# A change to a kernel

A Trainium2 kernel in raw Bass. Each change is traced through the code before it is run; then its result is given, and at the end why.

## The inputs

The reference program's inputs, by name, type and shape:

~~~text
L0_attn_x: float32 [4, 512, 128]
L0_attn_qkv_w: float32 [384, 128]
L0_attn_qkv_b: float32 [384]
L0_attn_proj_w: float32 [128, 128]
L0_attn_proj_b: float32 [128]
L0_ffn_w_gate: int32 [384, 128]
L0_ffn_w_up: int32 [384, 128]
L0_ffn_w_down: int32 [128, 384]
L1_attn_Wq: float32 [128, 128]
L1_attn_bq: float32 [128]
L1_attn_Wk: float32 [128, 128]
L1_attn_bk: float32 [128]
L1_attn_Wv: float32 [128, 128]
L1_attn_bv: float32 [128]
L1_attn_Wo: float32 [128, 128]
L1_attn_bo: float32 [128]
L1_attn_src_blocks: int32 [3]
L1_attn_tgt_blocks: int32 [3]
L1_ffn_gate_w: float32 [8, 128]
L1_ffn_gate_proj_w: float32 [8, 256, 128]
L1_ffn_up_proj_w: float32 [8, 256, 128]
L1_ffn_down_proj_w: float32 [8, 128, 256]
~~~

## The kernel

This version passes the check below. Parts that the changes do not touch are left out, as marked.

~~~python
from contextlib import ExitStack
import concourse.bass as bass
from concourse import mybir
F32 = mybir.dt.float32
BF16 = mybir.dt.bfloat16
I32 = mybir.dt.int32
ALU = mybir.AluOpType
ACT = mybir.ActivationFunctionType
AX_X = mybir.AxisListType.X
P = 128
EPS = 1e-5
MASKED = -1e30
def build(nc, x, wq, wk, wv, bq, bk, bv, wo, bo, wg_T, wu_T, wd_T, src_blocks, tgt_blocks, router_T, eg_T, eu_T,
          ed_T, out):
    B, S, D = x.shape
    H, HD = 16, 8
    NT = S // P
    U = 2 * B
    HID = wg_T.shape[1]
    HB = HID // P
    E, EH = eg_T.shape[1], eg_T.shape[2]
    EB = EH // P
    T = B * S
    CAP = int(1.25 * T / E)
    NB = S // 64
    QSCALE = HD ** -0.5
    NSRC = src_blocks.shape[0]
    PLACES = 2 * CAP
    JE = PLACES // P
    N_PLACES = E * PLACES
    ROW = D + 2
    HALF = PLACES // 2
    PROD_ROWS, MASK_ROW, M_ROW, ROWS = 48, 48, 56, 59
    SLOTS = (((0, 3, 1), (2, 5, 1)), ((3, 6, 2), (1, 6, 4)), ((4, 5, 1), (0, 1, 1)))
    z_dram = [[nc.dram_tensor(f"z{i}_{side}", (6, P, S), BF16, kind="Internal").ap() for side in range(2)]
              for i in range(2)]
    x_places = nc.dram_tensor("x_places", (N_PLACES + 2 * T, ROW), F32, kind="Internal").ap()
    y_tokens = nc.dram_tensor("y_tokens", (2 * T + N_PLACES, D), F32, kind="Internal").ap()
    with ExitStack() as ctx:
        def sb(name, shape, dt=F32):
            return ctx.enter_context(nc.sbuf_tensor(name, shape, dt))
        def sem(name):
            return ctx.enter_context(nc.semaphore(name))
        ident = sb("ident", [P, P])
# ... lines 45 to 47 left out
        zero_rows = sb("zero_rows", [NB, S], BF16)
        key_rows = sb("key_rows", [NB + 3, S], BF16)
# ... lines 50 to 81 left out
        part = [sb(f"part{i}", [P, 2, S], BF16) for i in range(3)]
        qk_f = sb("qk_f", [P, 2, S])
        QO = [sb(f"QO{i}", [P, H // 2, S], BF16) for i in range(3)]
        KO = [sb(f"KO{i}", [P, H // 2, S], BF16) for i in range(3)]
        Vp = [sb(f"Vp{i}", [P, NT, H, 32]) for i in range(2)]
        PT = sb("PT", [P, 4, 2, S])
# ... lines 88 to 96 left out
        h_all = sb("h_all", [P, 2 * EB * PLACES])
        h0_T = h_all[:, 0:HB * S].rearrange("p (i t) -> p i t", t=S)
        h1_T = h_all[:].rearrange("p (n i t) -> p n i t", n=2, i=EB)
        places = [sb(f"places{i}", [P, JE, D]) for i in range(2)]
        meta = sb("meta", [P, E, JE, 2])
        places_T = [sb(f"places_T{i}", [P, PLACES]) for i in range(2)]
        y_sb = [sb(f"y_sb{i}", [P, JE, D]) for i in range(2)]
        zero_f = sb("zero_f", [P, ROW])
        empty = sb("empty", [P, E * JE, 2])
        warm = sb("warm", [P, NT])
        neg_one = sb("neg_one", [P, NT])
        before = sb("before", [P, E, E], BF16)
# ... lines 109 to 128 left out
        ps = ctx.enter_context(nc.psum_tensor("ps", [P, 8, 512], F32))
        def ps_bf(bank):
            return ps[:, bank, :].bitcast(BF16)
        PV_BANK, SIDE = 6, 7
        first_loaded = sem("first_loaded")
        proj_loaded = sem("proj_loaded")
        ffn_loaded = sem("ffn_loaded")
        emptied = sem("emptied")
        empty_ready = sem("empty_ready")
        loaded = sem("loaded")
        x_loaded = [sem(f"x_loaded{b}") for b in range(B)]
        zeros = sem("zeros")
        consts = sem("consts")
        rows_set = sem("rows_set")
        cleared = sem("cleared")
        warmed = sem("warmed")
        first_ready = sem("first_ready")
        ready = sem("ready")
        pool_setup = sem("pool_setup")
# ... lines 148 to 158 left out
        xnT_ready = sem("xnT_ready")
        qk_ps = sem("qk_ps")
        qk_f_ready = sem("qk_f_ready")
        rest_ready = sem("rest_ready")
        part_ready = sem("part_ready")
        z_written = sem("z_written")
        first_rows = sem("first_rows")
        qk_rows = [sem(f"qk_rows{i}") for i in range(3)]
        v_ps = sem("v_ps")
        v_read = sem("v_read")
# ... lines 169 to 196 left out
        places_in = [sem(f"places_in{i}") for i in range(2)]
        places_ps = sem("places_ps")
        places_ready = sem("places_ready")
# ... lines 200 to 212 left out
        place_ready = sem("place_ready")
        route_links = sem("route_links")
        SLOTS_U = 16
        Z_WRITES, M_DMAS = 6, 2
        PAIRS_U, LEAD = 32, 24
        N_PAIRS = PAIRS_U * U
        EXPERTS_FROM = 4
        def layer(u):
            return u // B
        def seq(u):
            return u % B
# ... lines 224 to 229 left out
        def reads_of(u):
            return 16 * sum(4 if layer(v) == 0 else 32 for v in range(u % 3, u + 1, 3))
# ... lines 232 to 261 left out
        def pair_of(kind, n):
            return turn[kind, n] % 3
        def take_pair(pe, kind, n):
# ... lines 265 to 270 left out
            return i % 3
        def across(pair, a, z):
            return ps[:, 2 * pair:2 * pair + 2, :].rearrange("p k n -> p (k n)")[:, a:z]
        def empty_places(sp):
            sp.wait_ge(empty_ready, 2)
            dst = x_places[0:N_PLACES].rearrange("(e p j) d -> p e j d", p=P, j=JE)
            for e in range(E):
                sp.dma_start(dst[:, e, :, 0:D], zero_f[:, 0:D].unsqueeze(1).to_broadcast([P, JE, D])).then_inc(emptied, 16)
                sp.dma_start(dst[:, e, :, D:ROW], empty[:, e * JE:(e + 1) * JE, :]).then_inc(emptied, 16)
            for k in range(2):
                sp.dma_start(y_tokens[k * T:(k + 1) * T].rearrange("(p n) d -> p n d", p=P),
                             zero_f[:, 0:D].unsqueeze(1).to_broadcast([P, T // P, D])).then_inc(emptied, 16)
        N_EMPTIED = 16 * (2 * E + 2)
        def load_places(sp, e):
            if e == 0:
                sp.wait_ge(scattered, 16 * 2 * NT * B)
            if e >= 2:
                sp.wait_ge(places_ps, e - 1)
            src = x_places[e * PLACES:(e + 1) * PLACES].rearrange("(p j) d -> p j d", j=JE)
            sp.dma_start(places[e % 2][:], src[:, :, 0:D]).then_inc(places_in[e % 2], 16)
        def load_meta(sp):
            src = x_places[0:N_PLACES].rearrange("(e p j) d -> p e j d", p=P, j=JE)
            for e in range(E):
                sp.dma_start(meta[:, e], src[:, e, :, D:ROW]).then_inc(meta_in, 16)
        def results_of(pair):
            t = (Vp[0][:].rearrange("p k h f -> p (k h f)"), h_all[:])[pair]
# ... lines 297 to 312 left out
        def operand_writes(sp, p, side):
            if p >= 2 and side == 0:
                sp.wait_ge(qk_rows[(p - 2) % 3], reads_of(p - 2))
                if p == 2:
                    sp.wait_ge(first_rows, 16 * 4)
            for i in range(3):
                sp.wait_ge(part_ready, 6 * p + 3 * side + i + 1)
                a, z, step = SLOTS[i][side]
                dst = z_dram[p % 2][side].rearrange("s m t -> m s t")[:, a:z:step, :]
                n = len(range(a, z, step))
                sp.dma_start(dst, part[i][:, side, :].unsqueeze(1).to_broadcast([P, n, S])).then_inc(z_written, 16)
        def operand_reads_0(sp, p):
            sp.wait_ge(z_written, 16 * Z_WRITES * (p + 1))
            if p >= 3:
                sp.wait_ge(exp_done, 32 * (p - 2))
            src = [z_dram[p % 2][side].rearrange("s (d h) t -> (s d) h t", h=H) for side in range(2)]
            if p == 0:
                for a, landed in ((0, first_rows), (4, qk_rows[0])):
                    for half in range(2):
                        for side, t in ((0, QO), (1, KO)):
                            sp.dma_start(t[0][64 * half:64 * half + PROD_ROWS, a:a + 4],
                                         src[side][:, 8 * half + a:8 * half + a + 4, :]).then_inc(landed, 16)
            else:
                for half in range(2):
                    for side, t in ((0, QO), (1, KO)):
                        sp.dma_start(t[p % 3][64 * half:64 * half + PROD_ROWS],
                                     src[side][:, 8 * half:8 * half + 8, :]).then_inc(qk_rows[p % 3], 16)
        def operand_reads_1(sp, p, half):
            if half == 0:
                sp.wait_ge(z_written, 16 * Z_WRITES * (p + 1))
                sp.wait_ge(exp_done, 32 * (p - 2))
            for j in range(8):
                for side, t in ((0, QO), (1, KO)):
                    rows = t[p % 3][64 * half:64 * half + PROD_ROWS, j, :]
                    src = z_dram[p % 2][side].rearrange("s (d c) (h t) -> h (s d) c t", c=H, t=32)[8 * half + j]
                    sp.dma_start(rows.rearrange("p (c t) -> p c t", c=H), src).then_inc(qk_rows[p % 3], 16)
            if p < B + 3:
                sp.wait_ge(mask_ready, 1)
                dst = QO[p % 3][64 * half + MASK_ROW:64 * half + MASK_ROW + NB]
                src = mask_q[:].rearrange("p c b t -> p (c b t)").unsqueeze(1).to_broadcast([NB, 8, S])
                sp.dma_start(dst, src).then_inc(mask_rows, 16)
        def max_rows(sp, u, a):
            sp.wait_ge(mT_ready, 2 * u + a + 1)
            for half in range(2):
                row = 64 * half + M_ROW
                sp.dma_start(QO[u % 3][row:row + 3, 4 * a:4 * a + 4, :],
                             mT[12 * half:12 * half + 12, a, :]).then_inc(m_rows[a], 16)
        def sync_unit(sp, u):
# ... lines 361 to 381 left out
                load_places(sp, 7)
            if p < U and layer(p) == 1:
                operand_reads_1(sp, p, 1)
            if u == 0:
                empty_places(sp)
        def deviation(pool, p):
            pool.wait_ge(mv_ready, p + 1)
            pool.tensor_tensor(var_eps[:], mv[:, :, 1], eps_t[:], ALU.add).then_inc(rstd_ready, 1)
            pool.wait_ge(rstd_ready, 2 * p + 1)
            if p >= 1:
                pool.wait_ge(xn_ready, p)
            pool.tensor_tensor(rstd[:], var_eps[:], neg_half[:], ALU.pow).then_inc(rstd_ready, 1)
        def normalize(eng, p):
            eng.wait_ge(rstd_ready, 2 * p + 2)
            if p >= 2:
                eng.wait_ge(xnT_ps, p - 1)
            if p >= B + 2:
                eng.wait_ge(scattered, 16 * 2 * NT * (p - 1 - B))
            for t in range(NT):
                last = eng.tensor_scalar(xe[p % 2][:, t, 0, 0:D], xs[p][:, t, :], mv[:, t, 0:1], rstd[:, t:t + 1],
                                         ALU.subtract, ALU.mult)
            last.then_inc(xn_ready, 1)
# ... lines 404 to 417 left out
        def send_results(pool, e):
            if e == 0:
                pool.wait_ge(meta_in, 16 * E)
            pool.wait_ge(y_copied, e + 1)
            for j in range(JE):
                pool.wait_ge(exp_done, 2 * result_slot(e) + 2 + j)
                pool.indirect_dma_start(out=y_tokens[:], out_offset=bass.IndirectOffsetOnAxis(
                    ap=meta[:].bitcast(I32)[:, e, j, 0:1], axis=0), in_=y_sb[e % 2][:, j, :],
                    in_offset=None).then_inc(y_sent[e % 2], 16)
        def parts(eng, p, side):
            base, k = 6 * p + 3 * side, 2 * p + side
            f = qk_f[:, side, :]
            eng.wait_ge(qk_f_ready, k + 1)
            if p >= 1:
                eng.wait_ge(z_written, 16 * Z_WRITES * p)
            eng.tensor_copy(part[0][:, side, :], f).then_inc(part_ready, 1)
            eng.wait_ge(part_ready, base + 1)
            eng.tensor_tensor(f, f, part[0][:, side, :], ALU.subtract).then_inc(rest_ready, 1)
            eng.wait_ge(rest_ready, k + 1)
            eng.tensor_copy(part[1][:, side, :], f).then_inc(part_ready, 1)
            eng.wait_ge(part_ready, base + 2)
            eng.tensor_tensor(part[2][:, side, :], f, part[1][:, side, :], ALU.subtract).then_inc(part_ready, 1)
        def split_max(pool, u, a):
            bt = 2 * u + a
            m, r = (v[:, a].rearrange("p t (h j) -> p t h j", h=2) for v in (mx, mr))
            q = mp[:, a]
            pool.wait_ge(max_read, PAIRS_U // 2 * (bt + 1))
            if bt >= 2:
                pool.wait_ge(mT_ps, bt - 1)
            pool.tensor_copy(q[:, :, :, 0, :], m).then_inc(m_chain, 1)
            pool.wait_ge(m_chain, 3 * bt + 1)
            pool.tensor_tensor(r, m, q[:, :, :, 0, :], ALU.subtract).then_inc(m_chain, 1)
            pool.wait_ge(m_chain, 3 * bt + 2)
            pool.tensor_copy(q[:, :, :, 1, :], r).then_inc(m_chain, 1)
            pool.wait_ge(m_chain, 3 * bt + 3)
            pool.tensor_tensor(q[:, :, :, 2, :], r, q[:, :, :, 1, :], ALU.subtract).then_inc(m_split, 1)
        def residual_base(pool, u):
            L = layer(u)
# ... lines 456 to 527 left out
        def pool_unit(pool, u, route, masks):
# ... lines 529 to 532 left out
            if spread:
                scatter(pool, n, (0, 1), u, 0)
            split_max(pool, u, 1)
            if u == 0:
                dequantize(pool)
                empty_setup_pool(pool)
            if u == 1:
                pool.wait_ge(loaded, N_LOAD)
                pool.wait_ge(consts, N_CONST)
                scale_q(pool, 1).then_inc(ready, 1)
                mask_table(pool, masks)
            if p < U:
                parts(pool, p, 0)
                if spread:
# ... lines 547 to 564 left out
                split_max(pool, n, 0)
            if u == U - 2:
                send_results(pool, 1)
            if f < U and layer(f) == 1:
                choose_experts(pool, f, route)
            if p == U - 1:
                scatter(pool, p, (1, 2, 3), u, 12)
# ... lines 572 to 576 left out
        def qk_mm(pe, p, side, bank):
            pe.wait_ge(xnT_ready, p + 1)
            w = (w_q, w_k)[side][layer(p)]
            pe.matmul(ps[:, bank, :], w[:], xnT[p % 4][:], start=True, stop=True).then_inc(qk_ps, 1)
# ... lines 581 to 592 left out
        def value_bias(pe):
            pe.wait_ge(proj_loaded, 16 * 3)
            pe.matmul(ps[:, PV_BANK, 0:D], b_v0[:].to_broadcast([P, P]), w_proj[0][:], start=True, stop=True).then_inc(
                v_bias_ps, 1)
        def max_mms(pe, q):
            u, m = q // PAIRS_U, q % PAIRS_U
            s, qt, jj = m // 8, m % 8 // 2, m % 2
            if m == 0:
                if u == 0:
                    pe.wait_ge(first_rows, 16 * 4)
                else:
                    pe.wait_ge(qk_rows[u % 3], reads_of(u))
                if B <= u < B + 3:
                    pe.wait_ge(mask_rows, 32 * (u - B + 1))
            if q == PAIRS_U // 2:
                pe.wait_ge(qk_rows[0], reads_of(0))
            pair = take_pair(pe, "max", q)
            rows = PROD_ROWS if layer(u) == 0 else M_ROW
            for half in range(2):
                mm = pe.matmul(ps[:, 2 * pair + half, :], rows_of(QO[u % 3], half, 2 * s + jj, rows, (qt, qt + 1)),
                               rows_of(KO[u % 3], half, 2 * s + jj, rows, (0, NT)), start=True, stop=True)
            mm.then_inc(max_ps, 1)
        def max_transposes(pe, u, a):
            pe.wait_ge(m_split, 2 * u + a + 1)
            for t in range(NT):
                last = pe.transpose(ps_bf(SIDE)[0:24, t * P:(t + 1) * P],
                                    mp[:, a, t].rearrange("p h i j -> p (h i j)"), ident_bf[:])
            last.then_inc(mT_ps, 1)
# ... lines 621 to 682 left out
        def out_mms(pe, u, tiles):
            L = layer(u)
# ... lines 685 to 760 left out
                        pe.wait_ge(lg_ready, seq(f) + 1)
                max_transposes(pe, n, 0)
        def tensor_unit(pe, u):
            pe.wait_ge(m_rows[0], 16 * M_DMAS * (u + 1))
            for slot in range(SLOTS_U):
                if slot == 8:
                    pe.wait_ge(m_rows[1], 16 * M_DMAS * (u + 1))
                maxima = pairs_at(u, slot)
                score_mms(pe, u, slot, 0)
# ... lines 770 to 797 left out
        def xnT_copy(act, p, bank):
            act.wait_ge(xnT_ps, p + 1)
            act.copy(xnT[p % 4][:], ps[:, bank, :]).then_inc(xnT_ready, 1)
        def qk_copy(act, p, side, bank):
            act.wait_ge(qk_ps, 2 * p + side + 1)
            if p >= 1:
                act.wait_ge(part_ready, 6 * (p - 1) + 3 * side + 3)
            act.activation(qk_f[:, side, :], ps[:, bank, :], ACT.Identity,
                           bias=(b_q, b_k)[side][layer(p)][:]).then_inc(qk_f_ready, 1)
        def maxima_copy(act, u, a):
            act.wait_ge(mT_ps, 2 * u + a + 1)
            if u >= 1:
                act.wait_ge(m_rows[a], 16 * M_DMAS * u)
            act.copy(mT[:, a, :], ps_bf(SIDE)[0:24, 0:S]).then_inc(mT_ready, 1)
        def exponential(act, e):
            act.wait_ge(st_ps, e + 1)
# ... lines 814 to 822 left out
        def half_tanh(act, L, g):
# ... lines 824 to 827 left out
            elif L == 1:
                act.wait_ge(h_ready[0], HB * B)
            act.activation(th[:, g % 2, 0:n], ps[:, 2 * pair_of(f"gate{L}", g), 0:n], ACT.Tanh, scale=0.5).then_inc(
                tanh_done[L], 1)
        def places_copy(act, e):
            act.wait_ge(places_ps, e + 1)
            if e >= 2:
                act.wait_ge(up_ps[1], 4 * (e - 1))
            act.copy(places_T[e % 2][:], across(pair_of("places", e), 0, PLACES)).then_inc(places_ready, 1)
        def result_copy(act, e):
            act.wait_ge(expert_ps, e + 1)
            if e == 0:
                act.wait_ge(meta_in, 16 * E)
            if e >= 2:
                act.wait_ge(y_sent[e % 2], 16 * JE * (e // 2))
            for j in range(JE):
                last = act.activation(y_sb[e % 2][:, j, :], across(pair_of("expert", e), j * P, (j + 1) * P),
# ... lines 845 to 903 left out
        def statistics(dve, p):
            if p < B:
                dve.wait_ge(x_loaded[p], 16)
            else:
                dve.wait_ge(unit_done, p - B + 1)
            for t in range(NT):
                last = dve.bn_stats(stats[:, t, :], xs[p][:, t, :])
            last.then_inc(stats_done, 1)
            dve.wait_ge(stats_done, p + 1)
            if p >= 1:
                dve.wait_ge(xn_ready, p)
            for t in range(NT):
                last = dve.bn_aggr(mv[:, t, :], stats[:, t, :])
            last.then_inc(mv_ready, 1)
        def read_v(dve, p, bank):
            dve.wait_ge(v_ps, p + 1)
            if p >= 2:
                dve.wait_ge(pv_done, SLOTS_U * (p - 1))
            if p == 0:
                dve.wait_ge(cleared, N_CLEARED)
            for c in range(2):
                cols = slice(HD * c, HD * c + HD)
                if layer(p) == 0:
# ... lines 927 to 938 left out
        def add_value_bias(dve):
            dve.wait_ge(v_bias_ps, 1)
            dve.tensor_tensor(b_proj[0][:], ps[:, PV_BANK, 0:D], b_proj[0][:], ALU.add).then_inc(v_bias_added, 1)
        def read_max(dve, q):
            u, m = q // PAIRS_U, q % PAIRS_U
            s, qt, jj = m // 8, m % 8 // 2, m % 2
            a = s // 2
            if m % 16 == 0 and u >= 1:
                dve.wait_ge(m_split, 2 * u + a - 1)
            pair = pair_of("max", q)
            col = 2 * (s % 2) + jj
            dve.wait_ge(max_ps, q + 1)
            dve.tensor_reduce(mx[:, a, qt, col:col + 5:4], ps[:, 2 * pair:2 * pair + 2, :], AX_X, ALU.max,
                              negate=True).then_inc(max_read, 1)
# ... lines 953 to 1045 left out
        proj_loads = [(b_v0[:], bv[0][:, None]), (w_proj[0][:], wo[0]),
                      (b_proj[0][:], bo[0][None, :].to_broadcast([P, D]))]
        ffn_loads = [(wg[:].bitcast(I32), wg_T), (wu[:].bitcast(I32), wu_T), (wd[:].bitcast(I32), wd_T.rearrange("(b p) d -> p b d", p=P))]
# ... lines 1049 to 1056 left out
        N_LOAD, N_FIRST = 16 * len(loads), 16 * len(first_loads)
        def load_x(sp, b):
            sp.dma_start(xs[b][:], x[b].rearrange("(t p) d -> p t d", p=P)).then_inc(x_loaded[b], 16)
        def first_setup_pool(pool):
            pool.memset(eps_t[:], EPS).then_inc(zeros, 1)
            pool.memset(neg_half[:], -0.5).then_inc(zeros, 1)
            pool.wait_ge(zeros, 2)
            for n, t in enumerate((ident, ident_bf)):
                pool.memset(t[:], 0.0).then_inc(consts, 1)
                pool.wait_ge(consts, 2 * n + 1)
                pool.affine_select(out=t[:], in_=t[:], compare_op=ALU.not_equal, fill=1.0, base=0,
                                   pattern=[[-1, P]], channel_multiplier=1).then_inc(consts, 1)
        def rows_setup_pool(pool):
            pool.memset(zero_rows[:], 0.0).then_inc(consts, 1)
            pool.memset(key_rows[:], 1.0).then_inc(consts, 1)
            pool.wait_ge(consts, N_IDENT + 2)
            pool.tensor_copy(key_rows[0:NB].rearrange("p (c b t) -> p c b t", c=H, b=NB),
                             ident[0:NB, 0:NB].unsqueeze(1).unsqueeze(3).to_broadcast([NB, H, NB, 4])).then_inc(
                                 consts, 1)
        N_IDENT, N_ROWS, N_CONST, N_CLEARED = 4, 7, 18, 6
        def values_setup_pool(pool):
            for v in Vp:
                pool.memset(v[:], 0.0).then_inc(cleared, 1)
            pool.wait_ge(cleared, 2)
            for v in Vp:
                for c in range(2):
                    pool.memset(v[:].rearrange("p t (ri c j) f -> p c (t ri) j f", c=2, j=2)[
                        :, c, :, :, 16 + c:17 + c], 1.0).then_inc(cleared, 1)
        def setup_pool(pool):
            pool.memset(ones_bf[:], 1.0).then_inc(pool_setup, 1)
            pool.memset(tri[:], 1.0).then_inc(consts, 1)
            pool.wait_ge(consts, N_ROWS + 1)
            pool.affine_select(out=tri[:], in_=tri[:], compare_op=ALU.is_ge, fill=0.0, base=0,
                               pattern=[[1, P]], channel_multiplier=-1).then_inc(consts, 1)
            pool.memset(neg_one[:], -1.0).then_inc(consts, 1)
            pool.memset(carry[:, 0, :], 0.0).then_inc(consts, 1)
            pool.memset(before[:], 1.0).then_inc(consts, 1)
            pool.wait_ge(consts, N_ROWS + 5)
            pool.affine_select(out=before[:], in_=before[:], compare_op=ALU.is_ge, fill=0.0, base=-1,
                               pattern=[[1, E], [-1, E]], channel_multiplier=0).then_inc(consts, 1)
            pool.iota(blk_q[:], pattern=[[1, NB]], base=0, channel_multiplier=0,
                      allow_small_or_imprecise_dtypes=True).then_inc(consts, 1)
            pool.iota(blk_k[:], pattern=[[0, NB]], base=0, channel_multiplier=1,
                      allow_small_or_imprecise_dtypes=True).then_inc(consts, 1)
            pool.iota(place_base[:], pattern=[[0, NT], [CAP, 2], [PLACES, E]], base=-1, channel_multiplier=0,
                      allow_small_or_imprecise_dtypes=True).then_inc(consts, 1)
            pool.iota(dest_0[:], pattern=[[P, NT], [T, 2]], base=0, channel_multiplier=1,
                      allow_small_or_imprecise_dtypes=True).then_inc(consts, 1)
            pool.iota(dump_0[:], pattern=[[P, NT], [T, 2]], base=N_PLACES, channel_multiplier=1,
                      allow_small_or_imprecise_dtypes=True).then_inc(consts, 1)
        def empty_setup_pool(pool):
            pool.memset(zero_f[:], 0.0).then_inc(empty_ready, 1)
            pool.memset(empty[:], 0.0).then_inc(pool_setup, 1)
            pool.wait_ge(pool_setup, 5)
            pool.iota(empty[:].bitcast(I32).rearrange("p (e j) c -> p e j c", j=JE)[:, :, :, 0],
                      pattern=[[PLACES, E], [1, JE]], base=2 * T, channel_multiplier=JE).then_inc(empty_ready, 1)
        def dequantize(pool):
            pool.wait_ge(ffn_loaded, 16 * len(ffn_loads))
            for n_w, f in enumerate((wg, wu, wd)):
                pool.tensor_copy(f[:], f[:].bitcast(I32)).then_inc(pool_setup, 1)
                pool.wait_ge(pool_setup, n_w + 2)
                last = pool.tensor_scalar(f[:], f[:], 1.0 / 127.0, None, ALU.mult)
            last.then_inc(ready, 1)
        def scale_q(eng, L):
            eng.tensor_scalar(w_q[L][:], w_q[L][:], QSCALE, None, ALU.mult)
            return eng.tensor_scalar(b_q[L][:], b_q[L][:], QSCALE, None, ALU.mult)
        def row_constants(sp, i):
            sp.wait_ge(consts, N_ROWS)
            for half in range(2):
                lo = 64 * half + MASK_ROW
                sp.dma_start(QO[i][lo:lo + NB], zero_rows[:].unsqueeze(1).to_broadcast([NB, 8, S])).then_inc(
                    rows_set, 16)
                sp.dma_start(KO[i][lo:lo + NB + 3], key_rows[:].unsqueeze(1).to_broadcast([NB + 3, 8, S])).then_inc(
                    rows_set, 16)
        N_ROW_DMAS = 12
        def mask_table(pool, chain):
            pool.tensor_copy(st_f[:], st_i[:]).then_inc(mask_in, 1)
            pool.wait_ge(mask_in, 1)
# ... lines 1135 to 1154 left out
        def _(sp):
            load_x(sp, 0)
            for dst, src in first_loads:
                sp.dma_start(dst, src).then_inc(first_loaded, 16)
            load_x(sp, 1)
            operand_writes(sp, 0, 0)
            operand_writes(sp, 0, 1)
            operand_reads_0(sp, 0)
            row_constants(sp, 0)
            for dst, src in proj_loads:
                sp.dma_start(dst, src).then_inc(proj_loaded, 16)
            load_x(sp, 2)
            operand_writes(sp, 1, 0)
            operand_writes(sp, 1, 1)
            operand_reads_0(sp, 1)
            row_constants(sp, 1)
            row_constants(sp, 2)
            max_rows(sp, 0, 0)
            for dst, src in ffn_loads:
                sp.dma_start(dst, src).then_inc(ffn_loaded, 16)
            load_x(sp, 3)
            for dst, src in loads:
                sp.dma_start(dst, src).then_inc(loaded, 16)
            for u in range(U):
                sync_unit(sp, u)
            for pair in range(2):
                load_results(sp, pair)
            for b in range(B):
                store(sp, b)
            sp.wait_ge(stored, 16 * B)
        @block.gpsimd
        def _(pool):
            first_setup_pool(pool)
            deviation(pool, 0)
            rows_setup_pool(pool)
            deviation(pool, 1)
            normalize(pool, 1)
            values_setup_pool(pool)
            parts(pool, 1, 0)
            parts(pool, 1, 1)
            deviation(pool, 2)
            normalize(pool, 2)
            split_max(pool, 0, 0)
            setup_pool(pool)
            residual_base(pool, 0)
            route, masks = Chain(pool, route_links), Chain(pool, mask_links)
            for u in range(U):
                pool_unit(pool, u, route, masks)
            for e in range(3, E):
                send_results(pool, e)
        @block.vector
        def _(dve):
            statistics(dve, 0)
            dve.wait_ge(first_loaded, N_FIRST)
            scale_q(dve, 0).then_inc(first_ready, 1)
            normalize(dve, 0)
            statistics(dve, 1)
            parts(dve, 0, 0)
            parts(dve, 0, 1)
            read_v(dve, 0, 5)
            for q in range(10):
                read_max(dve, q)
            statistics(dve, 2)
            for q in range(10, 16):
                read_max(dve, q)
            add_value_bias(dve)
            for q in range(16, LEAD):
                read_max(dve, q)
            for u in range(U):
                vector_unit(dve, u)
            last_vector(dve)
        @block.scalar
        def _(act):
            act.wait_ge(zeros, 1)
            act.activation(warm[:], eps_t[:], ACT.Exp).then_inc(warmed, 1)
            xnT_copy(act, 0, SIDE)
            qk_copy(act, 0, 0, PV_BANK)
            qk_copy(act, 0, 1, 4)
            xnT_copy(act, 1, SIDE)
            qk_copy(act, 1, 0, SIDE)
            qk_copy(act, 1, 1, SIDE)
            maxima_copy(act, 0, 0)
            for u in range(U):
                scalar_unit(act, u)
            last_scalar(act)
        @block.tensor
        def _(pe):
            pe.wait_ge(consts, N_IDENT)
            xnT_mms(pe, 0, SIDE)
            pe.wait_ge(first_ready, 1)
            qk_mm(pe, 0, 0, PV_BANK)
            qk_mm(pe, 0, 1, 4)
            v_mms(pe, 0, 5)
            xnT_mms(pe, 1, SIDE)
            qk_mm(pe, 1, 0, SIDE)
            pe.wait_ge(v_read, 1)
            for q in range(5):
                max_mms(pe, q)
            pe.wait_ge(qk_f_ready, 3)
            qk_mm(pe, 1, 1, SIDE)
            for q in range(5, 10):
                max_mms(pe, q)
            for q in range(10, 16):
                max_mms(pe, q)
            value_bias(pe)
            for q in range(16, 20):
                max_mms(pe, q)
            pe.wait_ge(qk_f_ready, 4)
            max_transposes(pe, 0, 0)
            for q in range(20, LEAD):
                max_mms(pe, q)
            pe.wait_ge(v_bias_added, 1)
            pe.wait_ge(rows_set, 16 * N_ROW_DMAS)
            pe.wait_ge(mT_ready, 1)
            for u in range(U):
                tensor_unit(pe, u)
            last_tensor(pe)
def kernel(L0_attn_x, L0_attn_qkv_w, L0_attn_qkv_b, L0_attn_proj_w, L0_attn_proj_b, L0_ffn_w_gate, L0_ffn_w_up,
# ... lines 1273 to 1289 left out
    arrays = {
# ... lines 1291 to 1296 left out
        "bv": np.stack([heads_grouped(np.tile(qkv_b[None, 256:384], (128, 1)))[:, 0], blocks_last(L1_attn_bv)]),
# ... lines 1298 to 1306 left out
    args = {n: nc.dram_tensor("in_" + n, a.shape, mybir.dt.from_np(a.dtype), kind="ExternalInput").ap()
            for n, a in arrays.items()}
    out = nc.dram_tensor("out_y", arrays["x"].shape, F32, kind="ExternalOutput").ap()
# ... lines 1310 to 1313 left out
~~~

## The check

Each version is built for the chip and then run in the instruction-level simulator with its race detector on. The run must end, and the outputs must be finite and agree with the reference within bounds. A version can fail by a data race, a semaphore race, a deadlock, NaN or inf, wrong values, a read of memory that it has not written, or a refusal by the build. The simulator fills memory that was never written with NaN and refuses most reads of bytes that still belong to an earlier tile.

## Change 1, to the kernel above

~~~diff
--- before.py
+++ after.py
@@ -97,12 +97,14 @@
         h_all = sb("h_all", [P, 2 * EB * PLACES])
         h0_T = h_all[:, 0:HB * S].rearrange("p (i t) -> p i t", t=S)
         h1_T = h_all[:].rearrange("p (n i t) -> p n i t", n=2, i=EB)
-        places = [sb(f"places{i}", [P, JE, D]) for i in range(2)]
+        expert_io = sb("expert_io", [P, 6 * PLACES])
+        places, y_sb = ([expert_io[:, n * PLACES:(n + 1) * PLACES].rearrange("p (j d) -> p j d", d=D)
+                         for n in range(first, first + 2)] for first in (0, 2))
+        places_T = [expert_io[:, n * PLACES:(n + 1) * PLACES] for n in range(4, 6)]
+        N_FILL = E // 2 * JE * ROW
+        fill = expert_io[:, 0:N_FILL]
+        fill_zero = expert_io[:, N_FILL:N_FILL + 8 * D]
         meta = sb("meta", [P, E, JE, 2])
-        places_T = [sb(f"places_T{i}", [P, PLACES]) for i in range(2)]
-        y_sb = [sb(f"y_sb{i}", [P, JE, D]) for i in range(2)]
-        zero_f = sb("zero_f", [P, ROW])
-        empty = sb("empty", [P, E * JE, 2])
         warm = sb("warm", [P, NT])
         neg_one = sb("neg_one", [P, NT])
         before = sb("before", [P, E, E], BF16)
@@ -139,7 +141,8 @@
         x_loaded = [sem(f"x_loaded{b}") for b in range(B)]
         zeros = sem("zeros")
         consts = sem("consts")
-        rows_set = sem("rows_set")
+        rows_made = sem("rows_made")
+        rows_set = [sem(f"rows_set{i}") for i in range(3)]
         cleared = sem("cleared")
         warmed = sem("warmed")
         first_ready = sem("first_ready")
@@ -161,8 +164,8 @@
         qk_f_ready = sem("qk_f_ready")
         rest_ready = sem("rest_ready")
         part_ready = sem("part_ready")
-        z_written = sem("z_written")
-        first_rows = sem("first_rows")
+        z_written = [sem(f"z_written{side}") for side in range(2)]
+        first_rows = [sem(f"first_rows{i}") for i in range(2)]
         qk_rows = [sem(f"qk_rows{i}") for i in range(3)]
         v_ps = sem("v_ps")
         v_read = sem("v_read")
@@ -213,7 +216,7 @@
         place_ready = sem("place_ready")
         route_links = sem("route_links")
         SLOTS_U = 16
-        Z_WRITES, M_DMAS = 6, 2
+        Z_WRITES, M_DMAS = 3, 2
         PAIRS_U, LEAD = 32, 24
         N_PAIRS = PAIRS_U * U
         EXPERTS_FROM = 4
@@ -271,23 +274,23 @@
             return i % 3
         def across(pair, a, z):
             return ps[:, 2 * pair:2 * pair + 2, :].rearrange("p k n -> p (k n)")[:, a:z]
-        def empty_places(sp):
-            sp.wait_ge(empty_ready, 2)
-            dst = x_places[0:N_PLACES].rearrange("(e p j) d -> p e j d", p=P, j=JE)
-            for e in range(E):
-                sp.dma_start(dst[:, e, :, 0:D], zero_f[:, 0:D].unsqueeze(1).to_broadcast([P, JE, D])).then_inc(emptied, 16)
-                sp.dma_start(dst[:, e, :, D:ROW], empty[:, e * JE:(e + 1) * JE, :]).then_inc(emptied, 16)
-            for k in range(2):
-                sp.dma_start(y_tokens[k * T:(k + 1) * T].rearrange("(p n) d -> p n d", p=P),
-                             zero_f[:, 0:D].unsqueeze(1).to_broadcast([P, T // P, D])).then_inc(emptied, 16)
-        N_EMPTIED = 16 * (2 * E + 2)
+        def empty_places(sp, part):
+            sp.wait_ge(empty_ready, part + 1)
+            if part == 0:
+                for k in range(2):
+                    sp.dma_start(y_tokens[k * T:(k + 1) * T].rearrange("(p m n) d -> p m (n d)", p=P, n=8),
+                                 fill_zero.unsqueeze(1).to_broadcast([P, T // P // 8, 8 * D])).then_inc(emptied, 16)
+            first = part * (E // 2) * PLACES
+            sp.dma_start(x_places[first:first + E // 2 * PLACES].rearrange("(e p j) d -> p e (j d)", p=P, j=JE),
+                         fill.rearrange("p (e n) -> p e n", e=E // 2)).then_inc(emptied, 16)
+        N_EMPTIED = 16 * 4
         def load_places(sp, e):
             if e == 0:
                 sp.wait_ge(scattered, 16 * 2 * NT * B)
             if e >= 2:
                 sp.wait_ge(places_ps, e - 1)
             src = x_places[e * PLACES:(e + 1) * PLACES].rearrange("(p j) d -> p j d", j=JE)
-            sp.dma_start(places[e % 2][:], src[:, :, 0:D]).then_inc(places_in[e % 2], 16)
+            sp.dma_start(places[e % 2], src[:, :, 0:D]).then_inc(places_in[e % 2], 16)
         def load_meta(sp):
             src = x_places[0:N_PLACES].rearrange("(e p j) d -> p e j d", p=P, j=JE)
             for e in range(E):
@@ -314,32 +317,37 @@
             if p >= 2 and side == 0:
                 sp.wait_ge(qk_rows[(p - 2) % 3], reads_of(p - 2))
                 if p == 2:
-                    sp.wait_ge(first_rows, 16 * 4)
+                    for landed in first_rows:
+                        sp.wait_ge(landed, 16 * 4)
             for i in range(3):
                 sp.wait_ge(part_ready, 6 * p + 3 * side + i + 1)
                 a, z, step = SLOTS[i][side]
                 dst = z_dram[p % 2][side].rearrange("s m t -> m s t")[:, a:z:step, :]
                 n = len(range(a, z, step))
-                sp.dma_start(dst, part[i][:, side, :].unsqueeze(1).to_broadcast([P, n, S])).then_inc(z_written, 16)
+                sp.dma_start(dst, part[i][:, side, :].unsqueeze(1).to_broadcast([P, n, S])).then_inc(
+                    z_written[side], 16)
         def operand_reads_0(sp, p):
-            sp.wait_ge(z_written, 16 * Z_WRITES * (p + 1))
             if p >= 3:
                 sp.wait_ge(exp_done, 32 * (p - 2))
-            src = [z_dram[p % 2][side].rearrange("s (d h) t -> (s d) h t", h=H) for side in range(2)]
-            if p == 0:
-                for a, landed in ((0, first_rows), (4, qk_rows[0])):
-                    for half in range(2):
-                        for side, t in ((0, QO), (1, KO)):
-                            sp.dma_start(t[0][64 * half:64 * half + PROD_ROWS, a:a + 4],
-                                         src[side][:, 8 * half + a:8 * half + a + 4, :]).then_inc(landed, 16)
-            else:
+            for half in range(2):
+                for side, t in ((0, QO), (1, KO)):
+                    if half == 0:
+                        sp.wait_ge(z_written[side], 16 * Z_WRITES * (p + 1))
+                    src = z_dram[p % 2][side].rearrange("s (d h) t -> (s d) h t", h=H)
+                    sp.dma_start(t[p % 3][64 * half:64 * half + PROD_ROWS],
+                                 src[:, 8 * half:8 * half + 8, :]).then_inc(qk_rows[p % 3], 16)
+        def first_reads(sp):
+            for side, a, n, landed in ((0, 0, 2, first_rows[0]), (0, 2, 2, first_rows[1]), (1, 0, 2, first_rows[0]),
+                                       (1, 2, 2, first_rows[1]), (0, 4, 4, qk_rows[0]), (1, 4, 4, qk_rows[0])):
+                sp.wait_ge(z_written[side], 16 * Z_WRITES)
+                src = z_dram[0][side].rearrange("s (d h) t -> (s d) h t", h=H)
                 for half in range(2):
-                    for side, t in ((0, QO), (1, KO)):
-                        sp.dma_start(t[p % 3][64 * half:64 * half + PROD_ROWS],
-                                     src[side][:, 8 * half:8 * half + 8, :]).then_inc(qk_rows[p % 3], 16)
+                    sp.dma_start((QO, KO)[side][0][64 * half:64 * half + PROD_ROWS, a:a + n],
+                                 src[:, 8 * half + a:8 * half + a + n, :]).then_inc(landed, 16)
         def operand_reads_1(sp, p, half):
             if half == 0:
-                sp.wait_ge(z_written, 16 * Z_WRITES * (p + 1))
+                for side in range(2):
+                    sp.wait_ge(z_written[side], 16 * Z_WRITES * (p + 1))
                 sp.wait_ge(exp_done, 32 * (p - 2))
             for j in range(8):
                 for side, t in ((0, QO), (1, KO)):
@@ -382,8 +390,8 @@
                 load_places(sp, 7)
             if p < U and layer(p) == 1:
                 operand_reads_1(sp, p, 1)
-            if u == 0:
-                empty_places(sp)
+            if u < 2:
+                empty_places(sp, u)
         def deviation(pool, p):
             pool.wait_ge(mv_ready, p + 1)
             pool.tensor_tensor(var_eps[:], mv[:, :, 1], eps_t[:], ALU.add).then_inc(rstd_ready, 1)
@@ -429,7 +437,7 @@
             f = qk_f[:, side, :]
             eng.wait_ge(qk_f_ready, k + 1)
             if p >= 1:
-                eng.wait_ge(z_written, 16 * Z_WRITES * p)
+                eng.wait_ge(z_written[side], 16 * Z_WRITES * p)
             eng.tensor_copy(part[0][:, side, :], f).then_inc(part_ready, 1)
             eng.wait_ge(part_ready, base + 1)
             eng.tensor_tensor(f, f, part[0][:, side, :], ALU.subtract).then_inc(rest_ready, 1)
@@ -533,14 +541,8 @@
             if spread:
                 scatter(pool, n, (0, 1), u, 0)
             split_max(pool, u, 1)
-            if u == 0:
-                dequantize(pool)
-                empty_setup_pool(pool)
-            if u == 1:
-                pool.wait_ge(loaded, N_LOAD)
-                pool.wait_ge(consts, N_CONST)
-                scale_q(pool, 1).then_inc(ready, 1)
-                mask_table(pool, masks)
+            if u < 2:
+                empty_setup_pool(pool, u)
             if p < U:
                 parts(pool, p, 0)
                 if spread:
@@ -565,6 +567,11 @@
                 split_max(pool, n, 0)
             if u == U - 2:
                 send_results(pool, 1)
+            if u == 0:
+                pool.wait_ge(loaded, N_LOAD)
+                pool.wait_ge(consts, N_CONST)
+                scale_q(pool, 1).then_inc(ready, 1)
+                mask_table(pool, masks)
             if f < U and layer(f) == 1:
                 choose_experts(pool, f, route)
             if p == U - 1:
@@ -599,11 +606,13 @@
             s, qt, jj = m // 8, m % 8 // 2, m % 2
             if m == 0:
                 if u == 0:
-                    pe.wait_ge(first_rows, 16 * 4)
+                    pe.wait_ge(first_rows[0], 16 * 4)
                 else:
                     pe.wait_ge(qk_rows[u % 3], reads_of(u))
                 if B <= u < B + 3:
                     pe.wait_ge(mask_rows, 32 * (u - B + 1))
+            if q == PAIRS_U // 4:
+                pe.wait_ge(first_rows[1], 16 * 4)
             if q == PAIRS_U // 2:
                 pe.wait_ge(qk_rows[0], reads_of(0))
             pair = take_pair(pe, "max", q)
@@ -761,6 +770,8 @@
                         pe.wait_ge(lg_ready, seq(f) + 1)
                 max_transposes(pe, n, 0)
         def tensor_unit(pe, u):
+            if u < 3:
+                pe.wait_ge(rows_set[u], 16 * N_ROW_DMAS)
             pe.wait_ge(m_rows[0], 16 * M_DMAS * (u + 1))
             for slot in range(SLOTS_U):
                 if slot == 8:
@@ -833,7 +844,7 @@
             act.wait_ge(places_ps, e + 1)
             if e >= 2:
                 act.wait_ge(up_ps[1], 4 * (e - 1))
-            act.copy(places_T[e % 2][:], across(pair_of("places", e), 0, PLACES)).then_inc(places_ready, 1)
+            act.copy(places_T[e % 2], across(pair_of("places", e), 0, PLACES)).then_inc(places_ready, 1)
         def result_copy(act, e):
             act.wait_ge(expert_ps, e + 1)
             if e == 0:
@@ -919,8 +930,8 @@
             dve.wait_ge(v_ps, p + 1)
             if p >= 2:
                 dve.wait_ge(pv_done, SLOTS_U * (p - 1))
-            if p == 0:
-                dve.wait_ge(cleared, N_CLEARED)
+            if p < 2:
+                dve.wait_ge(cleared, N_CLEARED * (p + 1))
             for c in range(2):
                 cols = slice(HD * c, HD * c + HD)
                 if layer(p) == 0:
@@ -1066,32 +1077,32 @@
                 pool.wait_ge(consts, 2 * n + 1)
                 pool.affine_select(out=t[:], in_=t[:], compare_op=ALU.not_equal, fill=1.0, base=0,
                                    pattern=[[-1, P]], channel_multiplier=1).then_inc(consts, 1)
-        def rows_setup_pool(pool):
-            pool.memset(zero_rows[:], 0.0).then_inc(consts, 1)
-            pool.memset(key_rows[:], 1.0).then_inc(consts, 1)
-            pool.wait_ge(consts, N_IDENT + 2)
-            pool.tensor_copy(key_rows[0:NB].rearrange("p (c b t) -> p c b t", c=H, b=NB),
-                             ident[0:NB, 0:NB].unsqueeze(1).unsqueeze(3).to_broadcast([NB, H, NB, 4])).then_inc(
-                                 consts, 1)
-        N_IDENT, N_ROWS, N_CONST, N_CLEARED = 4, 7, 18, 6
-        def values_setup_pool(pool):
-            for v in Vp:
-                pool.memset(v[:], 0.0).then_inc(cleared, 1)
-            pool.wait_ge(cleared, 2)
-            for v in Vp:
-                for c in range(2):
-                    pool.memset(v[:].rearrange("p t (ri c j) f -> p c (t ri) j f", c=2, j=2)[
-                        :, c, :, :, 16 + c:17 + c], 1.0).then_inc(cleared, 1)
+        def rows_setup(dve):
+            dve.memset(zero_rows[:], 0.0).then_inc(rows_made, 1)
+            dve.memset(key_rows[:], 1.0).then_inc(rows_made, 1)
+            dve.wait_ge(rows_made, 2)
+            dve.wait_ge(consts, N_IDENT)
+            dve.tensor_copy(key_rows[0:NB].rearrange("p (c b t) -> p c b t", c=H, b=NB),
+                            ident[0:NB, 0:NB].unsqueeze(1).unsqueeze(3).to_broadcast([NB, H, NB, 4])).then_inc(
+                                rows_made, 1)
+        N_IDENT, N_CONST, N_CLEARED = 4, 15, 3
+        def values_setup_pool(pool, i):
+            v = Vp[i]
+            pool.memset(v[:], 0.0).then_inc(cleared, 1)
+            pool.wait_ge(cleared, N_CLEARED * i + 1)
+            for c in range(2):
+                pool.memset(v[:].rearrange("p t (ri c j) f -> p c (t ri) j f", c=2, j=2)[
+                    :, c, :, :, 16 + c:17 + c], 1.0).then_inc(cleared, 1)
         def setup_pool(pool):
             pool.memset(ones_bf[:], 1.0).then_inc(pool_setup, 1)
             pool.memset(tri[:], 1.0).then_inc(consts, 1)
-            pool.wait_ge(consts, N_ROWS + 1)
+            pool.wait_ge(consts, N_IDENT + 1)
             pool.affine_select(out=tri[:], in_=tri[:], compare_op=ALU.is_ge, fill=0.0, base=0,
                                pattern=[[1, P]], channel_multiplier=-1).then_inc(consts, 1)
             pool.memset(neg_one[:], -1.0).then_inc(consts, 1)
             pool.memset(carry[:, 0, :], 0.0).then_inc(consts, 1)
             pool.memset(before[:], 1.0).then_inc(consts, 1)
-            pool.wait_ge(consts, N_ROWS + 5)
+            pool.wait_ge(consts, N_IDENT + 5)
             pool.affine_select(out=before[:], in_=before[:], compare_op=ALU.is_ge, fill=0.0, base=-1,
                                pattern=[[1, E], [-1, E]], channel_multiplier=0).then_inc(consts, 1)
             pool.iota(blk_q[:], pattern=[[1, NB]], base=0, channel_multiplier=0,
@@ -1104,12 +1115,15 @@
                       allow_small_or_imprecise_dtypes=True).then_inc(consts, 1)
             pool.iota(dump_0[:], pattern=[[P, NT], [T, 2]], base=N_PLACES, channel_multiplier=1,
                       allow_small_or_imprecise_dtypes=True).then_inc(consts, 1)
-        def empty_setup_pool(pool):
-            pool.memset(zero_f[:], 0.0).then_inc(empty_ready, 1)
-            pool.memset(empty[:], 0.0).then_inc(pool_setup, 1)
-            pool.wait_ge(pool_setup, 5)
-            pool.iota(empty[:].bitcast(I32).rearrange("p (e j) c -> p e j c", j=JE)[:, :, :, 0],
-                      pattern=[[PLACES, E], [1, JE]], base=2 * T, channel_multiplier=JE).then_inc(empty_ready, 1)
+        def empty_setup_pool(pool, part):
+            if part == 0:
+                pool.memset(expert_io[:, 0:N_FILL + 8 * D], 0.0).then_inc(pool_setup, 1)
+                pool.wait_ge(pool_setup, 5)
+            else:
+                pool.wait_ge(emptied, 16 * 3)
+            pool.iota(fill.bitcast(I32).rearrange("p (e j d) -> p e j d", e=E // 2, d=ROW)[:, :, :, D],
+                      pattern=[[PLACES, E // 2], [1, JE]], base=2 * T + part * (E // 2) * PLACES,
+                      channel_multiplier=JE).then_inc(empty_ready, 1)
         def dequantize(pool):
             pool.wait_ge(ffn_loaded, 16 * len(ffn_loads))
             for n_w, f in enumerate((wg, wu, wd)):
@@ -1121,14 +1135,14 @@
             eng.tensor_scalar(w_q[L][:], w_q[L][:], QSCALE, None, ALU.mult)
             return eng.tensor_scalar(b_q[L][:], b_q[L][:], QSCALE, None, ALU.mult)
         def row_constants(sp, i):
-            sp.wait_ge(consts, N_ROWS)
+            sp.wait_ge(rows_made, 3)
             for half in range(2):
                 lo = 64 * half + MASK_ROW
                 sp.dma_start(QO[i][lo:lo + NB], zero_rows[:].unsqueeze(1).to_broadcast([NB, 8, S])).then_inc(
-                    rows_set, 16)
+                    rows_set[i], 16)
                 sp.dma_start(KO[i][lo:lo + NB + 3], key_rows[:].unsqueeze(1).to_broadcast([NB + 3, 8, S])).then_inc(
-                    rows_set, 16)
-        N_ROW_DMAS = 12
+                    rows_set[i], 16)
+        N_ROW_DMAS = 4
         def mask_table(pool, chain):
             pool.tensor_copy(st_f[:], st_i[:]).then_inc(mask_in, 1)
             pool.wait_ge(mask_in, 1)
@@ -1157,21 +1171,21 @@
             for dst, src in first_loads:
                 sp.dma_start(dst, src).then_inc(first_loaded, 16)
             load_x(sp, 1)
+            load_x(sp, 2)
+            for dst, src in proj_loads:
+                sp.dma_start(dst, src).then_inc(proj_loaded, 16)
             operand_writes(sp, 0, 0)
             operand_writes(sp, 0, 1)
-            operand_reads_0(sp, 0)
+            first_reads(sp)
             row_constants(sp, 0)
-            for dst, src in proj_loads:
-                sp.dma_start(dst, src).then_inc(proj_loaded, 16)
-            load_x(sp, 2)
+            for dst, src in ffn_loads:
+                sp.dma_start(dst, src).then_inc(ffn_loaded, 16)
             operand_writes(sp, 1, 0)
             operand_writes(sp, 1, 1)
             operand_reads_0(sp, 1)
+            max_rows(sp, 0, 0)
             row_constants(sp, 1)
             row_constants(sp, 2)
-            max_rows(sp, 0, 0)
-            for dst, src in ffn_loads:
-                sp.dma_start(dst, src).then_inc(ffn_loaded, 16)
             load_x(sp, 3)
             for dst, src in loads:
                 sp.dma_start(dst, src).then_inc(loaded, 16)
@@ -1185,17 +1199,18 @@
         @block.gpsimd
         def _(pool):
             first_setup_pool(pool)
+            values_setup_pool(pool, 0)
             deviation(pool, 0)
-            rows_setup_pool(pool)
             deviation(pool, 1)
             normalize(pool, 1)
-            values_setup_pool(pool)
+            setup_pool(pool)
             parts(pool, 1, 0)
             parts(pool, 1, 1)
             deviation(pool, 2)
             normalize(pool, 2)
+            values_setup_pool(pool, 1)
+            dequantize(pool)
             split_max(pool, 0, 0)
-            setup_pool(pool)
             residual_base(pool, 0)
             route, masks = Chain(pool, route_links), Chain(pool, mask_links)
             for u in range(U):
@@ -1204,6 +1219,7 @@
                 send_results(pool, e)
         @block.vector
         def _(dve):
+            rows_setup(dve)
             statistics(dve, 0)
             dve.wait_ge(first_loaded, N_FIRST)
             scale_q(dve, 0).then_inc(first_ready, 1)
@@ -1212,13 +1228,9 @@
             parts(dve, 0, 0)
             parts(dve, 0, 1)
             read_v(dve, 0, 5)
-            for q in range(10):
-                read_max(dve, q)
             statistics(dve, 2)
-            for q in range(10, 16):
-                read_max(dve, q)
             add_value_bias(dve)
-            for q in range(16, LEAD):
+            for q in range(LEAD):
                 read_max(dve, q)
             for u in range(U):
                 vector_unit(dve, u)
@@ -1247,24 +1259,17 @@
             v_mms(pe, 0, 5)
             xnT_mms(pe, 1, SIDE)
             qk_mm(pe, 1, 0, SIDE)
-            pe.wait_ge(v_read, 1)
-            for q in range(5):
-                max_mms(pe, q)
             pe.wait_ge(qk_f_ready, 3)
             qk_mm(pe, 1, 1, SIDE)
-            for q in range(5, 10):
-                max_mms(pe, q)
-            for q in range(10, 16):
-                max_mms(pe, q)
             value_bias(pe)
-            for q in range(16, 20):
+            pe.wait_ge(v_read, 1)
+            for q in range(20):
                 max_mms(pe, q)
             pe.wait_ge(qk_f_ready, 4)
             max_transposes(pe, 0, 0)
             for q in range(20, LEAD):
                 max_mms(pe, q)
             pe.wait_ge(v_bias_added, 1)
-            pe.wait_ge(rows_set, 16 * N_ROW_DMAS)
             pe.wait_ge(mT_ready, 1)
             for u in range(U):
                 tensor_unit(pe, u)
~~~

### Trace

1. Hunks in order.
   - `expert_io` replaces `places`, `y_sb`, `places_T`, `zero_f` and `empty`. Its `fill` and `fill_zero` views alias them.
   - `rows_set` becomes three semaphores, and `rows_made` is new.
   - `z_written` and `first_rows` become pairs, with `Z_WRITES` 3.
   - `empty_places` takes two parts, with `N_EMPTIED` 64.
   - `operand_writes` increments `z_written[side]`; `operand_reads_0`, the new `first_reads` and `operand_reads_1` use per-side waits.
   - `parts` waits on `z_written[side]`.
   - `pool_unit` moves `dequantize`, `scale_q` and `mask_table`, and calls `empty_setup_pool` twice.
   - `max_mms` gains a wait at q = 8, and `tensor_unit` waits on `rows_set[u]`.
   - `read_v` waits on `cleared` per `Vp`.
   - Row setup moves to VectorE, `consts` thresholds shrink, and the setup orders of all queues change.

2. Shapes. B = 4, S = 512, D = 128 and E = 8 fit the printed loops, so T = 2048, CAP = 320, PLACES = 640, JE = 5, ROW = 130, U = 8. `N_FILL` = 4·5·130 = 2600, and `fill_zero` covers 2600 to 3624, inside 3840 columns. The y DMA is [128, 2, 1024] on both sides. The x DMA is [128, 4, 650] on both sides. The iota writes column 128 of each 130-word row in 4×5 rows, base 4096 and then 4096 + 2560, the same values as before. SBUF use falls.

3. Are the aliases of `expert_io` ordered? The memset brings `pool_setup` to 5 (ones_bf 1, dequantize 3, memset 1), and the iota waits for 5. Part 0 issues three DMAs, 48 in all. The second iota waits `emptied` ≥ 48, and the fourth DMA is not issued until `empty_ready` reaches 2, so only those three can meet that wait. `load_places` begins after `scattered`. Whether `scatter` waits `N_EMPTIED` is in left-out lines. Given that wait, y_sb and places_T writes follow through places_in and PE. Nothing printed breaks this.

4. Can part 1's wait deadlock? `empty_places(sp, 0)` ends `sync_unit` 0, and its inputs are from earlier Pool work; Pool waits only in unit 1. Lines of `sync_unit` are left out, but no printed cycle appears.

5. Read counts. `first_reads` gives first_rows[0] sides 0 and 1 × two halves = 4 DMAs = 64, first_rows[1] = 64, and qk_rows[0] = 64 = `reads_of(0)`. In `max_mms`, q 0–7 reads heads 0 and 1 of each half, q 8–15 heads 2 and 3 of each half, q 16 on heads 4 and up of each half. The three waits match.

6. `rows_set[i]` gets 4 DMAs = 64 = 16·`N_ROW_DMAS`. Layer-0 maxima use 48 rows only, so rows 48 up are first read in `tensor_unit`, after the wait. `max_rows(sp, 0, 0)` writes QO rows 56–58, while the constants write QO rows 48–55: disjoint. Mask rows at p = 4 follow `exp_done` ≥ 64, hence unit 1, which waited on rows_set[1].

7. `consts`: 4 for the identities, then waits at 5 and 9, then 15 in total, all from Pool. VectorE's key-row copy waits `consts` ≥ 4 and rows_made 2. `cleared` is 3 per Vp, and `read_v` asks 3 and then 6. These agree.

8. PE order: `value_bias` needs proj_loaded, now issued before any operand write. Bank 6 was drained, since qk_f_ready ≥ 3 precedes it. `dequantize` on Pool needs ffn_loaded, issued before `operand_writes(sp, 1, 0)`. No cycle shows.

9. Now `z_written` in `parts`. Before: `eng.wait_ge(z_written, 16 * Z_WRITES * p)` with Z_WRITES 6, so for p = 1 the wait was 96, all six writes of both sides. Side 1's writes wait `part_ready` 4, 5 and 6, so VectorE's `parts(dve, 0, 1)` was wholly finished. After: `parts(pool, 1, 0)` waits `z_written[0]` ≥ 48, the three side-0 writes only, which need `part_ready` 1, 2, 3.
   Question: does anything else put `parts(dve, 0, 1)` before `parts(pool, 1, 0)`? Both increment the one `part_ready`.

10. Pool's other waits there: `qk_f_ready` ≥ 3. The third increment is `qk_copy(act, 1, 0, SIDE)`, which waits qk_ps ≥ 3 and `part_ready` ≥ 6·0 + 0 + 3 = 3, so again only VectorE's side 0. Its matmul waits xnT_ready 2, which comes from `normalize(pool, 1)`. That rests on `statistics(dve, 1)`, issued on VectorE ahead of both `parts` calls. `deviation(pool, 1)` waits mv_ready 2 and xn_ready 1. `setup_pool` has its own counters. The bodies of `xnT_mms` and `v_mms` are not printed; the visible dependences of the projection give them no reason to wait for operand parts. No printed line orders the pair.

11. By hand: `part_ready` = 3 after side 0. VectorE is at side 1, base 3: it issues the copy into part[0][:, 1, :] and then `eng.wait_ge(part_ready, base + 1)`, i.e. 4. SP waits 4, 5, 6 for `operand_writes(sp, 0, 1)`. With side-0 writes landed and qk_f_ready 3, Pool copies to part[0][:, 0, :] and adds one. If that increment comes first, value 4 is reached without VectorE's copy being complete, so VectorE's subtract and SP's DMA may read part[0] side 1 too soon. Likewise 5 + 1 = 6 can release SP on part[2], or `qk_copy(act, 1, 1)`, which waits for 6 before overwriting qk_f side 1. Pool then blocks at 7, so it adds exactly one extra. The Trainium skill's overview says each engine has its own instruction stream and they synchronize only through semaphores; here none separates the two.

12. Does timing save it? Three VectorE operations may usually end before three DMA completions, so the values may come out right in a run. That is no ordering: VectorE's last three increments and Pool's first remain concurrent, and the waits at 4, 5 and 6 can be met by different increments.

13. Later trips: p ≥ 2 parts, as far as printed, are issued by Pool alone, and `parts(pool, 1, 1)` follows on that queue. The fault is confined to the hand-over from p = 0 to p = 1. `rest_ready` does not share it, since Pool's increment comes after its wait at 7.

14. Weighing: the aliasing, the row constants and the counts close on printed lines, apart from the left-out `scatter` wait. The `part_ready` hand-over lost the only wait that ordered it, on every schedule. The data hazard on part and qk_f is a consequence of the ambiguous wait, so the forecast is a semaphore race reported on `part_ready`.

Verdict before the run: it fails with a semaphore race (chance of passing: 13 in 100).

### Result

The version failed with a semaphore race.

~~~text
SemaphoreRace: Pool (I-534) increments semaphore 136:part_ready from 6 to 7 and is not ordered after DVE (I-1670)'s wait for it >= 4, which can be met by DVE (I-1668) (incremented it to 4) and also by this update: on hardware the wait may pass after either.
~~~

## Trying a fix

Steps 9 to 11 found this fault. The message's Pool update from 6 to 7 is the first copy of `parts(pool, 1, 0)`; DVE's wait for 4 is `base + 1` in `parts(dve, 0, 1)`. Pool needs a wait for `part_ready` at its own `base`, 6, which leaves `z_written` split by side.

~~~diff
--- before.py
+++ after.py
@@ -439,4 +439,5 @@
             if p >= 1:
                 eng.wait_ge(z_written[side], 16 * Z_WRITES * p)
+                eng.wait_ge(part_ready, base)
             eng.tensor_copy(part[0][:, side, :], f).then_inc(part_ready, 1)
             eng.wait_ge(part_ready, base + 1)
~~~

Pool's seventh increment now follows VectorE's increments to 4, 5 and 6, so it cannot meet the waits for 4 and 5 on VectorE, for 4 to 6 on SP, or for 6 in `qk_copy`. No count changes. VectorE's side 1 needs nothing from Pool's `parts`, and any later call already needs `base` to pass `base + 1`, so no new deadlock appears. The remaining risk is a second fault hidden by this one, chiefly in left-out lines such as `scatter`. Chance of passing: 83 in 100.

The patched version passed the check.

The two runs bear out both forecasts and the cause that steps 9 to 11 give; the patched version was not run on a chip. The patch cures the fault and keeps `z_written` split by side. It gives up the overlap of Pool's first copy with VectorE's side 1, which works on other slices of `part` and `qk_f`. One `part_ready` per side, with `rest_ready` split too, could keep that overlap. Speed was not timed.

## Why change 1 failed

The message names an increment that is not ordered after a wait which it could meet. The rule behind it: on a shared counter, an increment that a wait for at least a count did not count, but which could meet that wait in place of one that it counted, must be ordered after the wait, or after the increments that it counted. Before the change, Pool's wait for 96 on `z_written` gave that order, because SP issues the last of those six writes only after `part_ready` ≥ 6.

A chip can be harmed (not run): an early Pool increment lets VectorE or SP read `part[0]` side 1 unfinished.

The trace in hindsight. The verdict before the run was right. Two details are false, and neither bears on the fault: step 1 says that the setup orders of all queues change, but the diff leaves ScalarE's block as it was, and step 12 counts three VectorE operations for side 1, where `parts` issues four, three of which raise `part_ready`. Step 9 decided it, and steps 10 and 11 closed the other paths. Step 12's remark that the usual timing may hide the fault fits the increment from 6 to 7. Step 13 is right for `rest_ready`: Pool increments it only after its wait for 7.

Steps 3, 4 and 10 leaned on left-out lines (`scatter`, `sync_unit`, `xnT_mms`, `v_mms`). The message settles step 10's: nothing orders the pair. The pass of the patched version shows no fault from the first two in the simulator.

To carry over. When a combined wait is split per side, check whether the old total also ordered two engines that increment another shared counter, and recount which of that counter's waits the earlier increment could now meet.
